# A change to a kernel

A Trainium2 kernel in Tile for eight cores. Each change is traced through the code before it is run; then its result is given, and at the end why.

## The reference

~~~python
import numpy as np
import jax
import jax.numpy as jnp
def _softmax(x, axis=-1):
    return jax.nn.softmax(x, axis=axis)
def _gelu(x):
    return jax.nn.gelu(x, approximate=True)
def _silu(x):
    return jax.nn.silu(x)
def _sigmoid(x):
    return jax.nn.sigmoid(x)
def _layernorm(x, axis=-1, eps=1e-05):
    m = jnp.mean(x, axis=axis, keepdims=True)
    v = jnp.var(x, axis=axis, keepdims=True)
    return (x - m) / jnp.sqrt(v + eps)
def _scatter_add(tgt, idx, src, axis=0):
    return tgt.at[idx].add(src)
def _segment_sum(src, seg, n):
    return jax.ops.segment_sum(src, seg, n)
kernel_name = 'mk_recurrent_d1_jaxref_r8_11203b'
def setup_float32(seed: int=0):
    np.random.seed(seed)
    _w = jnp.asarray
    def _L0_attn_setup():
        import jax, jax.numpy as jnp
        import numpy as np
        B, S, E, H = (2, 256, 512, 32)
        D = E // H
        ROPE_BASE = 10000.0
        MASK_VAL = -66504.0
        def _rope(x, cos, sin):
            x1, x2 = jnp.split(x, 2, axis=-1)
            return jnp.concatenate([x1 * cos - x2 * sin, x2 * cos + x1 * sin], axis=-1)
        key = jax.random.key(0)
        k1, k2, k3, k4, k5 = jax.random.split(key, 5)
        return {'hidden_states': jax.random.normal(k1, (B, S, E), dtype=jnp.float32), 'qkv_w': jax.random.normal(k2, (E, 3 * E), dtype=jnp.float32) * 0.02, 'qkv_b': jax.random.normal(k3, (3 * E,), dtype=jnp.float32) * 0.02, 'out_w': jax.random.normal(k4, (E, E), dtype=jnp.float32) * 0.02, 'out_b': jax.random.normal(k5, (E,), dtype=jnp.float32) * 0.02}
    _L0_attn_in = _L0_attn_setup()
    def _L0_ffn_setup():
        import jax, jax.numpy as jnp
        import numpy as np
        LORA_SCALE = 16.0 / jnp.sqrt(16.0)
        TOP_K = 2
        key = jax.random.key(0)
        k1, k2, k3, k4 = jax.random.split(key, 4)
        B_, S, D, O, E, R = (4, 256, 512, 512, 4, 16)
        x = jax.random.normal(k1, (B_, S, D), dtype=jnp.float32)
        router_w = jax.random.normal(k2, (E, D), dtype=jnp.float32) * 0.02
        A = jax.random.normal(k3, (E, R, D), dtype=jnp.float32) * 0.02
        B = jax.random.normal(k4, (O,), dtype=jnp.float32)
        B = jax.random.normal(k4, (E, O, R), dtype=jnp.float32) * 0.02
        return {'x': x, 'router_w': router_w, 'A': A, 'B': B}
    _L0_ffn_in = _L0_ffn_setup()
    _d = {'L0_attn_hidden_states': _L0_attn_in['hidden_states'], 'L0_attn_qkv_w': _L0_attn_in['qkv_w'], 'L0_attn_qkv_b': _L0_attn_in['qkv_b'], 'L0_attn_out_w': _L0_attn_in['out_w'], 'L0_attn_out_b': _L0_attn_in['out_b'], 'L0_ffn_router_w': _L0_ffn_in['router_w'], 'L0_ffn_A': _L0_ffn_in['A'], 'L0_ffn_B': _L0_ffn_in['B']}
    _x0 = _d['L0_attn_hidden_states']
    _d['L0_attn_hidden_states'] = jax.random.normal(jax.random.fold_in(jax.random.key(0), 1), (4, 256, 512), dtype=_x0.dtype)
    del _x0
    return _d
def reference_float32(L0_attn_hidden_states, L0_attn_qkv_w, L0_attn_qkv_b, L0_attn_out_w, L0_attn_out_b, L0_ffn_router_w, L0_ffn_A, L0_ffn_B):
    def _L0_attn_ref(hidden_states, qkv_w, qkv_b, out_w, out_b):
        import jax, jax.numpy as jnp
        import numpy as np
        B, S, E, H = (2, 256, 512, 32)
        D = E // H
        ROPE_BASE = 10000.0
        MASK_VAL = -66504.0
        def _rope(x, cos, sin):
            x1, x2 = jnp.split(x, 2, axis=-1)
            return jnp.concatenate([x1 * cos - x2 * sin, x2 * cos + x1 * sin], axis=-1)
        b, s, e = hidden_states.shape
        qkv = hidden_states @ qkv_w + qkv_b
        q, k, v = jnp.split(qkv, 3, axis=-1)
        q = q.reshape(b, s, H, D)
        k = k.reshape(b, s, H, D)
        v = v.reshape(b, s, H, D)
        half = D // 2
        inv_freq = 1.0 / ROPE_BASE ** (jnp.arange(0, half, dtype=jnp.float32) / half)
        ang = jnp.arange(s, dtype=jnp.float32)[:, None] * inv_freq[None, :]
        cos = jnp.cos(ang)[None, :, None, :]
        sin = jnp.sin(ang)[None, :, None, :]
        q = _rope(q, cos, sin)
        k = _rope(k, cos, sin)
        scale = 1.0 / jnp.sqrt(jnp.asarray(D, dtype=hidden_states.dtype))
        scores = jnp.einsum('bqhd,bkhd->bhqk', q, k) * scale
        causal = jnp.tril(jnp.ones((s, s), dtype=scores.dtype))
        scores = scores + (1.0 - causal) * MASK_VAL
        probs = jax.nn.softmax(scores, axis=-1)
        ctx = jnp.einsum('bhqk,bkhd->bqhd', probs, v).reshape(b, s, e)
        return ctx @ out_w + out_b
    def _L0_ffn_ref(x, router_w, A, B):
        import jax, jax.numpy as jnp
        import numpy as np
        LORA_SCALE = 16.0 / jnp.sqrt(16.0)
        TOP_K = 2
        D = x.shape[-1]
        flat = x.reshape(-1, D)
        logits = flat @ router_w.T
        topk_vals, topk_idx = jax.lax.top_k(logits, TOP_K)
        sparse = jnp.full_like(logits, -jnp.inf)
        rows = jnp.arange(logits.shape[0])[:, None]
        sparse = sparse.at[rows, topk_idx].set(topk_vals)
        gates = jax.nn.softmax(sparse, axis=-1)
        mid = jnp.einsum('tf,erf->ter', flat, A)
        all_deltas = jnp.einsum('ter,eor->teo', mid, B) * LORA_SCALE
        delta = jnp.einsum('te,teo->to', gates, all_deltas)
        return delta.reshape(*x.shape[:-1], -1)
    x = L0_attn_hidden_states
    xn = _layernorm(x, axis=-1)
    s = _L0_attn_ref(xn, L0_attn_qkv_w, L0_attn_qkv_b, L0_attn_out_w, L0_attn_out_b)
    g = _silu(_L0_ffn_ref(xn, L0_ffn_router_w, L0_ffn_A, L0_ffn_B))
    x = x + s * g
    return x
_drawn_inputs = setup_float32
def setup_float32(seed=0):
    import zlib
    import numpy as np
    out = dict(_drawn_inputs(seed))
    spreads = {}
    factors = {'L0_attn_qkv_w': 8.0,
     'L0_attn_qkv_b': 8.0,
     'L0_attn_out_w': 8.0,
     'L0_attn_out_b': 33.827,
     'L0_ffn_router_w': 8.0,
     'L0_ffn_A': 8.0,
     'L0_ffn_B': 8.0}
    for name, (base, spread) in spreads.items():
        noise = np.random.default_rng([zlib.crc32(name.encode()), seed]).standard_normal(out[name].shape)
        drawn = base * np.exp(spread * noise) if base else spread * noise
        out[name] = jnp.asarray(drawn.astype(out[name].dtype))
    for name, factor in factors.items():
        out[name] = (out[name] * factor).astype(out[name].dtype)
    return out
def setup_inputs():
    return {k: jnp.asarray(v).astype(jnp.bfloat16) for k, v in setup_float32(0).items()}
def reference(**inputs):
    out = reference_float32(**{k: v.astype(jnp.float32) for k, v in inputs.items()})
    return jax.tree.map(lambda v: v.astype(jnp.bfloat16), out)
~~~

## The kernel

This version passes the check below. Lines that stand in the diff are not repeated here, as marked.

~~~python
import numpy as np
import ml_dtypes
# ... lines 3 to 274 stand in the diff
            cc.wait_inc(recv, 16, acquire=[every[:]])
        ev = every[:].rearrange("p (b t) f -> p b t f", t=2)
        ob = out.rearrange("b (blk p) e -> p blk b e", p=64)
        nc.sync.dma_start(out=ob[:, 0, :, :], in_=ev[0:64, :, 0, :])
        nc.scalar.dma_start(out=ob[:, 3, :, :], in_=ev[64:128, :, 0, :])
        nc.sync.dma_start(out=ob[:, 1, :, :], in_=ev[0:64, :, 1, :])
        nc.scalar.dma_start(out=ob[:, 2, :, :], in_=ev[64:128, :, 1, :])
~~~

## The check

Each version is built for the chip and then run in the instruction-level simulator with its race detector on. The run must end, and the outputs must be finite and agree with the reference within bounds. A version can fail by a data race, a semaphore race, a deadlock, NaN or inf, wrong values, a read of memory that it has not written, or a refusal by the build. The simulator fills memory that was never written with NaN and refuses most reads of bytes that still belong to an earlier tile. Tile gives a tile its slot at its first write; tiles of one tag take their slots in the order in which the code first writes them, while other ready work may be reordered; a deadlock over slots is found when the kernel is built.

## Change 1, to the kernel above

~~~diff
--- before.py
+++ after.py
@@ -3,272 +3,306 @@
 import concourse.bass as bass
 import concourse.tile as tile
 from concourse import mybir
+from contextlib import ExitStack
 BF = mybir.dt.bfloat16
 F32 = mybir.dt.float32
 ALU = mybir.AluOpType
 ACT = mybir.ActivationFunctionType
 AX = mybir.AxisListType
+ET = mybir.EngineType
 C_SHIFT = 25.0
 def input_shard_spec():
     return {"L0_attn_hidden_states": (("core_a", "core_b"), None, None)}
+def _bf(a):
+    return np.ascontiguousarray(a, dtype=np.float32).astype(ml_dtypes.bfloat16)
+def _f32_as_bf(a):
+    return np.ascontiguousarray(a, dtype=np.float32).view(ml_dtypes.bfloat16)
 def _tables():
     inv = 1.0 / 10000.0 ** (np.arange(8) / 8.0)
     ang = np.arange(256)[:, None] * inv[None, :]
     cos, sin = np.cos(ang), np.sin(ang)
     full = np.concatenate([cos, cos, -sin, sin], axis=1).astype(np.float32)
+    p = np.arange(128)
     cst = np.zeros((128, 66), np.float32)
     cst[:, 0:32] = full[:128]
     cst[:, 32:64] = full[128:]
-    p = np.arange(128)
     cst[:, 64] = (p // 16) % 2 == 0
     cst[:, 65] = (p // 16) % 2 == 1
-    own_rope = np.zeros((2, 128, 32), np.float32)
-    mask = np.zeros((2, 128, 128), np.float32)
+    static = np.concatenate([_bf(np.eye(128)), _f32_as_bf(cst)], axis=1)
+    dyn = []
     k = np.arange(128)[:, None]
+    q = np.arange(64)[None, :]
     for h in range(2):
-        own_rope[h, :64] = full[64 * h:64 * h + 64]
-        own_rope[h, 64:] = full[128 + 64 * (1 - h):128 + 64 * (1 - h) + 64]
-        q = np.arange(64)[None, :]
-        mask[h, :, 0:64] = k <= 64 * h + q
-        mask[h, :, 64:128] = k <= 64 * (1 - h) + q
-    ident = np.eye(128, dtype=np.float32)
-    return cst, own_rope.reshape(256, 32), mask.reshape(256, 128), ident
+        rope = np.concatenate([full[64 * h:64 * h + 64], full[128 + 64 * (1 - h):192 + 64 * (1 - h)]], axis=0)
+        mask = np.concatenate([k <= 64 * h + q, k <= 64 * (1 - h) + q], axis=1).astype(np.float32)
+        dyn.append(np.concatenate([_bf(mask), _f32_as_bf(rope)], axis=1))
+    return static, np.concatenate(dyn, axis=0)
 def kernel(tc, ins, outs):
     nc = tc.nc
     out = outs[0]
     x = ins["L0_attn_hidden_states"]
-    Wqkv = ins["L0_attn_qkv_w"]
-    bqkv = ins["L0_attn_qkv_b"]
-    Wo = ins["L0_attn_out_w"]
-    bo = ins["L0_attn_out_b"]
-    rw = ins["L0_ffn_router_w"]
-    A = ins["L0_ffn_A"]
-    Bm = ins["L0_ffn_B"]
-    cst_np, own_np, mask_np, id_np = _tables()
-    bf = lambda a: np.ascontiguousarray(a).astype(ml_dtypes.bfloat16)
-    cst_d = nc.inline_tensor(cst_np, name="cst_f32")
-    own_d = nc.inline_tensor(own_np, name="own_rope")
-    mask_d = nc.inline_tensor(bf(mask_np), name="mask_bf")
-    id_d = nc.inline_tensor(bf(id_np), name="ident_bf")
-    from contextlib import ExitStack
+    wv = ins["L0_attn_qkv_w"][:, :].rearrange("(c p) n -> p c n", p=128)
+    static_np, dyn_np = _tables()
+    static_d = nc.inline_tensor(static_np, name="tab_static")
+    dyn_d = nc.inline_tensor(dyn_np, name="tab_dyn")
     with ExitStack() as es:
         sb = es.enter_context(tc.tile_pool(name="sb", bufs=1))
-        ps = es.enter_context(tc.tile_pool(name="ps", bufs=3, space=bass.MemoryType.PSUM))
-        po = es.enter_context(tc.tile_pool(name="po", bufs=2, space=bass.MemoryType.PSUM))
+        ps = es.enter_context(tc.tile_pool(name="ps", bufs=2, space=bass.MemoryType.PSUM))
+        pb = es.enter_context(tc.tile_pool(name="pb", bufs=4, space=bass.MemoryType.PSUM))
         def S2(name):
             return ps.tile([128, 1024], F32, tag="s", name=name)
-        def O1(name, shape, dt):
-            return po.tile(shape, dt, tag="o", name=name)
-        xs = sb.tile([128, 2, 512], BF, name="xs")
+        def B1(name, shape, dt):
+            return pb.tile(shape, dt, tag="b", name=name)
+        def T(shape, dt, name):
+            return sb.tile(shape, dt, name=name)
+        sched = es.enter_context(tc.manual_schedule(engines={ET.PE, ET.Activation, ET.DVE, ET.Pool, ET.SP}))
+        xs = T([128, 2, 512], BF, "xs")
         nc.sync.dma_start(out=xs[:], in_=x[0, :, :].rearrange("(t p) e -> p t e", p=128))
-        ident = sb.tile([128, 128], BF, name="ident")
-        nc.scalar.dma_start(out=ident[:], in_=id_d[:, :])
-        arw = sb.tile([68, 512], BF, name="arw")
-        nc.scalar.dma_start(out=arw[0:64, :], in_=A[:, :, :].rearrange("e r f -> (e r) f"))
-        nc.scalar.dma_start(out=arw[64:68, :], in_=rw[:, :])
-        w = sb.tile([128, 4, 1536], BF, name="w")
-        wv = Wqkv[:, :].rearrange("(c p) n -> p c n", p=128)
-        nc.scalar.dma_start(out=w[:, :, 512:1024], in_=wv[:, :, 512:1024])
-        cst = sb.tile([128, 66], F32, name="cst")
-        nc.scalar.dma_start(out=cst[:], in_=cst_d[:, :])
-        pid = nc.sync.partition_id()
-        h = pid % 2
-        xo = sb.tile([128, 512], BF, name="xo")
-        nc.sync.dma_start(out=xo[0:64, :], in_=x[0, bass.ds(h * 64, 64), :])
-        nc.sync.dma_start(out=xo[64:128, :], in_=x[0, bass.ds(192 - h * 64, 64), :])
-        nc.sync.dma_start(out=w[:, :, 0:512], in_=wv[:, :, 0:512])
-        nc.scalar.dma_start(out=w[:, :, 1024:1536], in_=wv[:, :, 1024:1536])
-        ownr = sb.tile([128, 32], F32, name="ownr")
-        nc.sync.dma_start(out=ownr[:], in_=own_d[bass.ds(h * 128, 128), :])
-        mask = sb.tile([128, 2, 64], BF, name="mask")
-        nc.sync.dma_start(out=mask[:].rearrange("p a b -> p (a b)"), in_=mask_d[bass.ds(h * 128, 128), :])
-        bias = sb.tile([128, 2048], BF, name="bias")
+        stt = T([128, 260], BF, "stt")
+        nc.sync.dma_start(out=stt[:], in_=static_d[:, :])
+        ident = stt[:, 0:128]
+        cst = stt[:, 128:260].bitcast(F32)
+        wk = [T([128, 4, 256], BF, f"wk{i}") for i in range(2)]
+        wq = [T([128, 4, 256], BF, f"wq{i}") for i in range(2)]
+        wvv = T([128, 4, 512], BF, "wvv")
+        wo = T([128, 4, 512], BF, "wo")
+        for i in range(2):
+            nc.sync.dma_start(out=wk[i][:], in_=wv[:, :, 512 + 256 * i:768 + 256 * i])
+            nc.sync.dma_start(out=wq[i][:], in_=wv[:, :, 256 * i:256 * i + 256])
+        nc.sync.dma_start(out=wvv[:], in_=wv[:, :, 1024:1536])
+        nc.sync.dma_start(out=wo[:], in_=ins["L0_attn_out_w"][:, :].rearrange("(c p) n -> p c n", p=128))
+        hP = nc.gpsimd.partition_id() % 2
+        xo = T([128, 512], BF, "xo")
+        nc.gpsimd.dma_start(out=xo[0:64, :], in_=x[0, bass.ds(hP * 64, 64), :])
+        nc.gpsimd.dma_start(out=xo[64:128, :], in_=x[0, bass.ds(192 - hP * 64, 64), :])
+        dyn = T([128, 192], BF, "dyn")
+        nc.gpsimd.dma_start(out=dyn[:], in_=dyn_d[bass.ds(hP * 128, 128), :])
+        mask = dyn[:, 0:128].rearrange("p (t q) -> p t q", t=2)
+        ropeq = dyn[:, 128:192].bitcast(F32)
+        wz = T([128, 512], BF, "wz")
+        nc.vector.memset(wz[:], 0.0)
+        bias = T([128, 2048], BF, "bias")
         nc.vector.memset(bias[:], 0.0)
-        nc.scalar.dma_start(out=bias[0:1, 0:1536], in_=bqkv[:].unsqueeze(0))
-        nc.scalar.dma_start(out=bias[0:1, 1536:2048], in_=bo[:].unsqueeze(0))
-        wo = sb.tile([128, 4, 512], BF, name="wo")
-        nc.sync.dma_start(out=wo[:], in_=Wo[:, :].rearrange("(c p) n -> p c n", p=128))
-        bb = sb.tile([128, 4, 64], BF, name="bb")
-        nc.scalar.dma_start(out=bb[:], in_=Bm[:, :, :].rearrange("e (p c) r -> p e (c r)", p=128))
-        bb2 = sb.tile([128, 4, 4, 16], BF, name="bb2")
-        nc.gpsimd.tensor_copy(out=bb2[:], in_=bb[:].rearrange("p e (c r) -> p c e r", c=4))
-        e0 = sb.tile([128, 128], BF, name="e0")
+        nc.gpsimd.dma_start(out=bias[0:1, 0:1536], in_=ins["L0_attn_qkv_b"][:].unsqueeze(0))
+        nc.gpsimd.dma_start(out=bias[0:1, 1536:2048], in_=ins["L0_attn_out_b"][:].unsqueeze(0))
+        arw = T([68, 512], BF, "arw")
+        nc.gpsimd.dma_start(out=arw[0:64, :], in_=ins["L0_ffn_A"][:, :, :].rearrange("e r f -> (e r) f"))
+        nc.gpsimd.dma_start(out=arw[64:68, :], in_=ins["L0_ffn_router_w"][:, :])
+        bb = T([128, 4, 64], BF, "bb")
+        nc.gpsimd.dma_start(out=bb[:], in_=ins["L0_ffn_B"][:, :, :].rearrange("e (p c) r -> p e (c r)", p=128))
+        hV = nc.vector.partition_id() % 2
+        e0 = T([128, 128], BF, "e0")
         nc.gpsimd.memset(e0[:], 0.0)
         nc.gpsimd.memset(e0[0:1, :], 1.0)
-        ones = sb.tile([128, 128], BF, name="ones")
+        ones = T([128, 128], BF, "ones")
         nc.gpsimd.memset(ones[:], 1.0)
-        vaug = sb.tile([128, 2, 32, 17], BF, name="vaug")
+        vaug = T([128, 2, 32, 17], BF, "vaug")
         nc.gpsimd.memset(vaug[:, :, :, 16:17], 1.0)
-        pt_lo = sb.tile([128, 32, 128], BF, name="pt_lo")
-        pt_hi = sb.tile([128, 32, 128], BF, name="pt_hi")
+        pt_lo = T([128, 32, 128], BF, "pt_lo")
+        pt_hi = T([128, 32, 128], BF, "pt_hi")
         nc.gpsimd.memset(pt_hi[:, :, 0:64], 0.0)
-        shift = sb.tile([128, 1], F32, name="shift")
-        nc.vector.memset(shift[:], -C_SHIFT)
-        warm = sb.tile([128, 1], F32, name="warm")
-        nc.scalar.activation(out=warm[:], in_=shift[:], func=ACT.Exp)
-        mv = sb.tile([128, 3, 2], F32, name="mv")
-        xt3 = [xs[:, 0, :], xs[:, 1, :], xo[:]]
-        rstd = sb.tile([128, 3], F32, name="rstd")
-        veps = sb.tile([128, 3], F32, name="veps")
-        mhalf = sb.tile([128, 2], F32, name="mhalf")
-        nc.gpsimd.memset(mhalf[:], -0.5)
-        for i in range(3):
-            st = sb.tile([128, 6], F32, name=f"st{i}")
-            nc.vector.bn_stats(out=st[:], in_=xt3[i])
-            nc.vector.bn_aggr(out=mv[:, i, :], in_=st[:])
-        for lo, hi in ((0, 2), (2, 3)):
-            nc.gpsimd.tensor_scalar(out=veps[:, lo:hi], in0=mv[:, lo:hi, 1], scalar1=1e-5, scalar2=None, op0=ALU.add)
-            nc.gpsimd.tensor_tensor(out=rstd[:, lo:hi], in0=veps[:, lo:hi], in1=mhalf[:, 0:hi - lo], op=ALU.pow)
-        xn = sb.tile([128, 3, 512], BF, name="xn")
-        for i in range(3):
-            nc.vector.tensor_scalar(out=xn[:, i, :], in0=xt3[i], scalar1=mv[:, i, 0:1], scalar2=rstd[:, i:i + 1],
+        lg = T([128, 8], F32, "lg")
+        nc.vector.memset(lg[:], -3e38)
+        epst = T([128, 2], F32, "epst")
+        nc.vector.memset(epst[:, 0:1], 1e-5)
+        nc.vector.memset(epst[:, 1:2], -C_SHIFT)
+        warm = T([128, 2], F32, "warm")
+        nc.scalar.activation(out=warm[:, 0:1], in_=epst[:, 0:1], func=ACT.Sqrt)
+        wp = B1("warmp", [128, 512], F32)
+        for i in range(11):
+            nc.tensor.matmul(wp[:], lhsT=wz[:, 0:128], rhs=wz[:], start=True, stop=True)
+        mv = T([128, 3, 2], F32, "mv")
+        sd = T([128, 3], F32, "sd")
+        rstd = T([128, 3], F32, "rstd")
+        xn = T([128, 2, 512], BF, "xn")
+        xnT = T([128, 4, 2, 128], BF, "xnT")
+        stats = [T([128, 6], F32, f"st{i}") for i in range(3)]
+        def ln_stats(i, src):
+            nc.vector.bn_stats(out=stats[i][:], in_=src)
+            nc.vector.bn_aggr(out=mv[:, i, :], in_=stats[i][:])
+            nc.scalar.activation(out=sd[:, i:i + 1], in_=mv[:, i, 1:2], func=ACT.Sqrt, bias=epst[:, 0:1])
+        def ln_apply(i):
+            nc.vector.reciprocal(out=rstd[:, i:i + 1], in_=sd[:, i:i + 1])
+            nc.vector.tensor_scalar(out=xn[:, i, :], in0=xs[:, i, :], scalar1=mv[:, i, 0:1], scalar2=rstd[:, i:i + 1],
                                     op0=ALU.subtract, op1=ALU.mult)
-        def transp(src, n, name, eng, rows=128, cols=128):
-            t = O1(name, [128, 4, 128], BF)
-            for c in range(n):
-                nc.tensor.transpose(t[0:cols, c, 0:rows], src(c), ident[0:rows, 0:rows])
+        def transp(srcs, name, rows=128, cols=128):
+            t = B1(name, [128, 4, 128], BF)
+            for c, s in enumerate(srcs):
+                nc.tensor.transpose(t[0:cols, c, 0:rows], s, ident[0:rows, 0:rows])
             return t
-        xnT = sb.tile([128, 4, 3, 128], BF, name="xnT")
-        xoT = sb.tile([128, 4, 128], BF, name="xoT")
-        arT = sb.tile([128, 4, 68], BF, name="arT")
-        bT = sb.tile([64, 512], BF, name="bT")
-        t = transp(lambda c: arw[:, c * 128:(c + 1) * 128], 4, "tar", None, rows=68)
-        nc.vector.tensor_copy(out=arT[:], in_=t[:, :, 0:68])
-        for i in range(3):
-            t = transp(lambda c: xn[:, i, c * 128:(c + 1) * 128], 4, f"txn{i}", None)
+        ln_stats(0, xs[:, 0, :])
+        ln_stats(1, xs[:, 1, :])
+        for i in range(2):
+            ln_apply(i)
+            t = transp([xn[:, i, c * 128:(c + 1) * 128] for c in range(4)], f"txn{i}")
             nc.scalar.copy(out=xnT[:, :, i, :], in_=t[:])
-        t = transp(lambda c: xo[:, c * 128:(c + 1) * 128], 4, "txo", None)
-        nc.vector.tensor_copy(out=xoT[:], in_=t[:])
-        def proj(i, col, name):
-            t = S2(name)
+        xqT = T([128, 4, 128], BF, "xqT")
+        nc.vector.tensor_copy(out=xqT[:, :, 0:64], in_=xnT[:, :, 0, bass.ds(hV * 64, 64)])
+        nc.vector.tensor_copy(out=xqT[:, :, 64:128], in_=xnT[:, :, 1, bass.ds(64 - hV * 64, 64)])
+        ln_stats(2, xo[:])
+        nc.vector.reciprocal(out=rstd[:, 2:3], in_=sd[:, 2:3])
+        nc.scalar.activation(out=warm[:, 1:2], in_=epst[:, 0:1], func=ACT.Exp)
+        KT = [T([128, 2, 256], BF, f"KT{i}") for i in range(2)]
+        QT = [T([128, 2, 2, 128], BF, f"QT{i}") for i in range(2)]
+        def proj(xT, wt, bcol, name):
+            t = B1(name, [128, 512], F32)
             for c in range(4):
-                nc.tensor.matmul(t[:, 0:512], lhsT=xnT[:, c, i, :], rhs=w[:, c, col:col + 512], start=(c == 0), stop=False)
-            nc.tensor.matmul(t[:, 0:512], lhsT=e0[:], rhs=bias[:, col:col + 512], start=False, stop=True)
+                nc.tensor.matmul(t[:, 0:256], lhsT=xT(c), rhs=wt[:, c, :], start=(c == 0), stop=False)
+            nc.tensor.matmul(t[:, 0:256], lhsT=e0[:], rhs=bias[:, bcol:bcol + 256], start=False, stop=True)
             return t
-        KT = sb.tile([128, 4, 2, 128], BF, name="KT")
-        QT = sb.tile([128, 4, 2, 128], BF, name="QT")
         def rope(t, tab, name):
-            cosb = tab[:, 0:16].unsqueeze(1).to_broadcast([128, 32, 16])
-            t1 = sb.tile([128, 32, 16], F32, name=f"t1{name}")
-            t2 = sb.tile([128, 32, 16], F32, name=f"t2{name}")
-            ro = sb.tile([128, 512], BF, name=f"ro{name}")
-            pv = t[:, 0:512].rearrange("p (h d) -> p h d", d=16)
-            nc.vector.tensor_tensor(out=t1[:], in0=pv, in1=cosb, op=ALU.mult)
+            t1 = T([128, 256], F32, f"t1{name}")
+            t2 = T([128, 16, 16], F32, f"t2{name}")
+            ro = T([128, 256], BF, f"ro{name}")
+            pv = t[:, 0:256].rearrange("p (h d) -> p h d", d=16)
+            nc.vector.tensor_tensor(out=t1[:].rearrange("p (h d) -> p h d", d=16), in0=pv,
+                                    in1=tab[:, 0:16].unsqueeze(1).to_broadcast([128, 16, 16]), op=ALU.mult)
             for s in range(2):
-                sinb = tab[:, 16 + 8 * s:24 + 8 * s].unsqueeze(1).to_broadcast([128, 32, 8])
-                nc.vector.tensor_tensor(out=t2[:, :, 8 * s:8 * s + 8], in0=pv[:, :, 8 - 8 * s:16 - 8 * s], in1=sinb, op=ALU.mult)
-            nc.gpsimd.tensor_tensor(out=ro[:], in0=t1[:].rearrange("p h d -> p (h d)"), in1=t2[:].rearrange("p h d -> p (h d)"), op=ALU.add)
+                nc.vector.tensor_tensor(out=t2[:, :, 8 * s:8 * s + 8], in0=pv[:, :, 8 - 8 * s:16 - 8 * s],
+                                        in1=tab[:, 16 + 8 * s:24 + 8 * s].unsqueeze(1).to_broadcast([128, 16, 8]), op=ALU.mult)
+            nc.gpsimd.tensor_tensor(out=ro[:], in0=t1[:], in1=t2[:].rearrange("p h d -> p (h d)"), op=ALU.add)
             return ro
+        ros = []
         for i in range(2):
-            t = proj(i, 512, f"kp{i}")
-            ro = rope(t, cst[:, 32 * i:32 * i + 32], f"k{i}")
-            tt = transp(lambda c: ro[:, c * 128:(c + 1) * 128], 4, f"tk{i}", None)
-            nc.scalar.copy(out=KT[:, :, i, :], in_=tt[:])
-        t = proj(2, 0, "qp")
-        ro = rope(t, ownr[:], "q")
-        tt = transp(lambda c: ro[:, c * 128:(c + 1) * 128], 4, "tq", None)
-        for s in range(2):
-            nc.scalar.activation(out=QT[:, :, s, :], in_=tt[:], func=ACT.Copy, scale=cst[:, 64 + s:65 + s])
-        for i in range(2):
-            t = proj(i, 1024, f"vp{i}")
-            nc.scalar.copy(out=vaug[:, i, :, 0:16], in_=t[:, 0:512].rearrange("p (h d) -> p h d", d=16))
-        for jp in range(2):
-            for gp in range(2):
-                t = S2(f"slo{jp}{gp}")
-                for gi in range(2):
-                    for ji in range(2):
-                        g, j = gp * 2 + gi, jp * 2 + ji
-                        nc.tensor.matmul(t[:, ji * 512 + gi * 256:ji * 512 + gi * 256 + 256],
-                                         lhsT=KT[32 * j:32 * j + 32, g, 0, :],
-                                         rhs=QT[32 * j:32 * j + 32, g, :, :].rearrange("p s q -> p (s q)"),
-                                         start=(gi == 0), stop=True, skip_group_check=True)
-                dst = pt_lo[:].rearrange("p (g j s) q -> p j g (s q)", g=4, j=4, s=2)
-                nc.scalar.activation(out=dst[:, jp * 2:jp * 2 + 2, gp * 2:gp * 2 + 2, :],
-                                     in_=t[:].rearrange("p (j g x) -> p j g x", j=2, g=2),
-                                     func=ACT.Exp, bias=shift[:], scale=0.25)
-                for ji in range(2):
-                    hv = pt_lo[:].rearrange("p (g j s) q -> p j g s q", g=4, j=4, s=2)[:, jp * 2 + ji, gp * 2:gp * 2 + 2, :, 0:64]
-                    mb = mask[:, 0, :].unsqueeze(1).unsqueeze(1).to_broadcast([128, 2, 2, 64])
-                    nc.vector.tensor_tensor(out=hv, in0=hv, in1=mb, op=ALU.mult)
-        for jp in range(2):
-            t = S2(f"shi{jp}")
-            for g in range(4):
+            r = []
+            for tk in range(2):
+                t = proj(lambda c: xnT[:, c, tk, :], wk[i], 512 + 256 * i, f"kp{i}{tk}")
+                r.append(rope(t, cst[:, 32 * tk:32 * tk + 32], f"k{i}{tk}"))
+            t = proj(lambda c: xqT[:, c, :], wq[i], 256 * i, f"qp{i}")
+            r.append(rope(t, ropeq, f"q{i}"))
+            ros.append(r)
+        def v_proj(i):
+            t = B1(f"vp{i}", [128, 512], F32)
+            for c in range(4):
+                nc.tensor.matmul(t[:], lhsT=xnT[:, c, i, :], rhs=wvv[:, c, :], start=(c == 0), stop=False)
+            nc.tensor.matmul(t[:], lhsT=e0[:], rhs=bias[:, 1024:1536], start=False, stop=True)
+            nc.scalar.copy(out=vaug[:, i, :, 0:16], in_=t[:].rearrange("p (h d) -> p h d", d=16))
+        def kq_T(i):
+            t = B1(f"tk{i}", [128, 2, 256], BF)
+            for tk in range(2):
+                for g in range(2):
+                    nc.tensor.transpose(t[:, g, tk * 128:tk * 128 + 128], ros[i][tk][:, g * 128:g * 128 + 128], ident)
+            nc.scalar.copy(out=KT[i][:], in_=t[:])
+            t = B1(f"tq{i}", [128, 2, 256], BF)
+            for g in range(2):
+                nc.tensor.transpose(t[:, g, 0:128], ros[i][2][:, g * 128:g * 128 + 128], ident)
+            for s in range(2):
+                nc.scalar.activation(out=QT[i][:, :, s, :], in_=t[:, :, 0:128], func=ACT.Copy, scale=cst[:, 64 + s:65 + s])
+        def scores_lo(i, jp):
+            t = S2(f"slo{i}{jp}")
+            for gi in range(2):
                 for ji in range(2):
                     j = jp * 2 + ji
-                    nc.tensor.matmul(t[:, ji * 512 + g * 128:ji * 512 + g * 128 + 128],
-                                     lhsT=KT[32 * j:32 * j + 32, g, 1, :],
-                                     rhs=QT[32 * j:32 * j + 32, g, :, 64:128],
-                                     start=(g == 0), stop=True, skip_group_check=True)
+                    nc.tensor.matmul(t[:, ji * 512 + gi * 256:ji * 512 + gi * 256 + 256],
+                                     lhsT=KT[i][32 * j:32 * j + 32, gi, 0:128],
+                                     rhs=QT[i][32 * j:32 * j + 32, gi, :, :].rearrange("p s q -> p (s q)"),
+                                     start=(gi == 0), stop=True, skip_group_check=True)
+            v = pt_lo[:].rearrange("p (g j s) q -> p j g (s q)", g=4, j=4, s=2)[:, jp * 2:jp * 2 + 2, i * 2:i * 2 + 2, :]
+            nc.scalar.activation(out=v, in_=t[:].rearrange("p (j g x) -> p j g x", j=2, g=2), func=ACT.Exp,
+                                 bias=epst[:, 1:2], scale=0.25)
             for ji in range(2):
-                j = jp * 2 + ji
-                hv = pt_hi[:].rearrange("p (g j s) q -> p j g s q", g=4, j=4, s=2)[:, j, :, :, 64:128]
-                nc.scalar.activation(out=hv, in_=t[:, ji * 512:ji * 512 + 512].rearrange("p (g s x) -> p g s x", g=4, s=2),
-                                     func=ACT.Exp, bias=shift[:], scale=0.25)
-                mb = mask[:, 1, :].unsqueeze(1).unsqueeze(1).to_broadcast([128, 4, 2, 64])
+                hv = pt_lo[:].rearrange("p (g j s) q -> p j g s q", g=4, j=4, s=2)[:, jp * 2 + ji, i * 2:i * 2 + 2, :, 0:64]
+                mb = mask[:, 0, :].unsqueeze(1).unsqueeze(1).to_broadcast([128, 2, 2, 64])
                 nc.vector.tensor_tensor(out=hv, in0=hv, in1=mb, op=ALU.mult)
-        tb = transp(lambda c: bb2[:, c, :, :].rearrange("p e r -> p (e r)"), 4, "tbb", None, cols=64)
-        nc.vector.tensor_copy(out=bT[:].rearrange("k (p c) -> k c p", c=4), in_=tb[0:64, :, :])
-        f = S2("ffn")
+        def scores_hi(i, jp):
+            t = S2(f"shi{i}{jp}")
+            for gi in range(2):
+                for ji in range(2):
+                    j = jp * 2 + ji
+                    nc.tensor.matmul(t[:, ji * 512 + gi * 128:ji * 512 + gi * 128 + 128],
+                                     lhsT=KT[i][32 * j:32 * j + 32, gi, 128:256],
+                                     rhs=QT[i][32 * j:32 * j + 32, gi, :, 64:128],
+                                     start=(gi == 0), stop=True, skip_group_check=True)
+            for ji in range(2):
+                hv = pt_hi[:].rearrange("p (g j s) q -> p j g s q", g=4, j=4, s=2)[:, jp * 2 + ji, i * 2:i * 2 + 2, :, 64:128]
+                nc.scalar.activation(out=hv, in_=t[:, ji * 512:ji * 512 + 256].rearrange("p (g s q) -> p g s q", g=2, s=2),
+                                     func=ACT.Exp, bias=epst[:, 1:2], scale=0.25)
+                mb = mask[:, 1, :].unsqueeze(1).unsqueeze(1).to_broadcast([128, 2, 2, 64])
+                nc.vector.tensor_tensor(out=hv, in0=hv, in1=mb, op=ALU.mult)
+        ctx = T([128, 32, 16], BF, "ctx")
+        def pv(half):
+            o = B1(f"pv{half}", [128, 16, 17], F32)
+            for hh in range(16):
+                hd = half * 16 + hh
+                nc.tensor.matmul(o[:, hh, :], lhsT=pt_lo[:, hd, :], rhs=vaug[:, 0, hd, :], start=True, stop=False)
+                nc.tensor.matmul(o[:, hh, :], lhsT=pt_hi[:, hd, :], rhs=vaug[:, 1, hd, :], start=False, stop=True)
+            rz = T([128, 16], F32, f"rz{half}")
+            nc.vector.reciprocal(out=rz[:], in_=o[:, :, 16])
+            nc.vector.tensor_tensor(out=ctx[:, half * 16:half * 16 + 16, :], in0=o[:, :, 0:16],
+                                    in1=rz[:].unsqueeze(2).to_broadcast([128, 16, 16]), op=ALU.mult)
+        arT = T([128, 4, 68], BF, "arT")
+        xoT = T([128, 4, 128], BF, "xoT")
+        bT = T([64, 512], BF, "bT")
+        bb2 = T([128, 4, 4, 16], BF, "bb2")
+        nc.gpsimd.tensor_copy(out=bb2[:], in_=bb[:].rearrange("p e (c r) -> p c e r", c=4))
+        v_proj(0)
+        kq_T(0)
+        scores_lo(0, 0)
+        scores_lo(0, 1)
+        kq_T(1)
+        scores_hi(0, 0)
+        scores_hi(0, 1)
+        v_proj(1)
+        scores_lo(1, 0)
+        t = transp([arw[:, c * 128:(c + 1) * 128] for c in range(4)], "tar", rows=68)
+        nc.vector.tensor_copy(out=arT[:], in_=t[:, :, 0:68])
+        t = transp([xo[:, c * 128:(c + 1) * 128] for c in range(4)], "txo")
+        nc.vector.tensor_copy(out=xoT[:], in_=t[:])
+        pv(0)
+        scores_lo(1, 1)
+        f = B1("ffn", [128, 512], F32)
         for c in range(4):
             nc.tensor.matmul(f[:, 0:68], lhsT=xoT[:, c, :], rhs=arT[:, c, :], start=(c == 0), stop=(c == 3))
         for c in range(4):
-            nc.tensor.matmul(f[:, 512:580], lhsT=ones[:], rhs=arT[:, c, :], start=(c == 0), stop=(c == 3))
-        md = sb.tile([128, 68], F32, name="md")
-        nc.vector.tensor_scalar(out=md[:], in0=f[:, 512:580], scalar1=mv[:, 2, 0:1], scalar2=None, op0=ALU.mult)
+            nc.tensor.matmul(f[:, 128:196], lhsT=ones[:], rhs=arT[:, c, :], start=(c == 0), stop=(c == 3))
+        t = transp([bb2[:, c, :, :].rearrange("p e r -> p (e r)") for c in range(4)], "tbb", cols=64)
+        nc.vector.tensor_copy(out=bT[:].rearrange("k (p c) -> k c p", c=4), in_=t[0:64, :, :])
+        md = T([128, 68], F32, "md")
+        nc.vector.tensor_scalar(out=md[:], in0=f[:, 128:196], scalar1=mv[:, 2, 0:1], scalar2=None, op0=ALU.mult)
         nc.vector.tensor_tensor(out=md[:], in0=f[:, 0:68], in1=md[:], op=ALU.subtract)
-        lg = sb.tile([128, 8], F32, name="lg")
-        nc.vector.memset(lg[:], -3e38)
         nc.vector.tensor_scalar(out=lg[:, 0:4], in0=md[:, 64:68], scalar1=rstd[:, 2:3], scalar2=None, op0=ALU.mult)
-        top = sb.tile([128, 8], F32, name="top")
+        top = T([128, 8], F32, "top")
         nc.vector.max(out=top[:], in_=lg[:])
-        dlt = sb.tile([128, 4], F32, name="dlt")
+        dlt = T([128, 4], F32, "dlt")
         nc.vector.tensor_scalar(out=dlt[:], in0=lg[:, 0:4], scalar1=top[:, 0:1], scalar2=None, op0=ALU.subtract)
-        eg = sb.tile([128, 4], F32, name="eg")
+        eg = T([128, 4], F32, "eg")
         nc.scalar.activation(out=eg[:], in_=dlt[:], func=ACT.Exp)
-        sel = sb.tile([128, 4], F32, name="sel")
+        scores_hi(1, 0)
+        sel = T([128, 4], F32, "sel")
         nc.vector.tensor_scalar(out=sel[:], in0=lg[:, 0:4], scalar1=top[:, 1:2], scalar2=None, op0=ALU.is_ge)
         nc.vector.tensor_tensor(out=eg[:], in0=eg[:], in1=sel[:], op=ALU.mult)
-        gs = sb.tile([128, 1], F32, name="gs")
+        gs = T([128, 1], F32, "gs")
         nc.vector.tensor_reduce(out=gs[:], in_=eg[:], axis=AX.X, op=ALU.add)
         nc.vector.reciprocal(out=gs[:], in_=gs[:])
         nc.vector.tensor_scalar(out=gs[:], in0=gs[:], scalar1=rstd[:, 2:3], scalar2=2.0, op0=ALU.mult, op1=ALU.mult)
         nc.vector.tensor_scalar(out=eg[:], in0=eg[:], scalar1=gs[:], scalar2=None, op0=ALU.mult)
-        gm = sb.tile([128, 64], BF, name="gm")
+        gm = T([128, 64], BF, "gm")
         nc.vector.tensor_tensor(out=gm[:].rearrange("p (e r) -> p e r", e=4), in0=md[:, 0:64].rearrange("p (e r) -> p e r", e=4),
                                 in1=eg[:].unsqueeze(2).to_broadcast([128, 4, 16]), op=ALU.mult)
-        tg = O1("tg", [128, 512], BF)
-        nc.tensor.transpose(tg[0:64, 0:128], gm[:], ident[:])
-        gmT = sb.tile([64, 128], BF, name="gmT")
+        scores_hi(1, 1)
+        tg = B1("tg", [128, 512], BF)
+        nc.tensor.transpose(tg[0:64, 0:128], gm[:], ident)
+        gmT = T([64, 128], BF, "gmT")
         nc.vector.tensor_copy(out=gmT[:], in_=tg[0:64, 0:128])
-        dl = S2("delta")
-        nc.tensor.matmul(dl[:, 0:512], lhsT=gmT[:], rhs=bT[:], start=True, stop=True)
-        th = sb.tile([128, 512], F32, name="th")
-        nc.scalar.activation(out=th[:], in_=dl[:, 0:512], func=ACT.Tanh)
-        gate = sb.tile([128, 512], F32, name="gate")
-        nc.vector.scalar_tensor_tensor(out=gate[:], in0=th[:], scalar=1.0, in1=dl[:, 0:512], op0=ALU.add, op1=ALU.mult)
-        ctx = sb.tile([128, 32, 16], BF, name="ctx")
-        for half in range(2):
-            o = O1(f"pv{half}", [128, 16, 17], F32)
-            for hh in range(16):
-                hd = half * 16 + hh
-                nc.tensor.matmul(o[:, hh, :], lhsT=pt_lo[:, hd, :], rhs=vaug[:, 0, hd, :], start=True, stop=False)
-                nc.tensor.matmul(o[:, hh, :], lhsT=pt_hi[:, hd, :], rhs=vaug[:, 1, hd, :], start=False, stop=True)
-            rz = sb.tile([128, 16], F32, name=f"rz{half}")
-            nc.vector.reciprocal(out=rz[:], in_=o[:, :, 16])
-            nc.vector.tensor_tensor(out=ctx[:, half * 16:half * 16 + 16, :], in0=o[:, :, 0:16],
-                                    in1=rz[:].unsqueeze(2).to_broadcast([128, 16, 16]), op=ALU.mult)
-        tt = transp(lambda c: ctx[:].rearrange("p h d -> p (h d)")[:, c * 128:(c + 1) * 128], 4, "tctx", None)
-        ctxT = sb.tile([128, 4, 128], BF, name="ctxT")
-        nc.scalar.copy(out=ctxT[:], in_=tt[:])
-        s = S2("sout")
+        pv(1)
+        dl = B1("delta", [128, 512], F32)
+        nc.tensor.matmul(dl[:], lhsT=gmT[:], rhs=bT[:], start=True, stop=True)
+        th = T([128, 512], F32, "th")
+        nc.scalar.activation(out=th[:], in_=dl[:], func=ACT.Tanh)
+        gate = T([128, 512], F32, "gate")
+        t = transp([ctx[:].rearrange("p h d -> p (h d)")[:, c * 128:(c + 1) * 128] for c in range(4)], "tctx")
+        ctxT = T([128, 4, 128], BF, "ctxT")
+        nc.scalar.copy(out=ctxT[:], in_=t[:])
+        nc.vector.scalar_tensor_tensor(out=gate[:], in0=th[:], scalar=1.0, in1=dl[:], op0=ALU.add, op1=ALU.mult)
+        s = B1("sout", [128, 512], F32)
         for c in range(4):
-            nc.tensor.matmul(s[:, 0:512], lhsT=ctxT[:, c, :], rhs=wo[:, c, :], start=(c == 0), stop=False)
-        nc.tensor.matmul(s[:, 0:512], lhsT=e0[:], rhs=bias[:, 1536:2048], start=False, stop=True)
-        sg = sb.tile([128, 512], BF, name="sg")
-        nc.vector.tensor_tensor(out=sg[:], in0=s[:, 0:512], in1=gate[:], op=ALU.mult)
-        y = sb.tile([128, 512], BF, name="y")
+            nc.tensor.matmul(s[:], lhsT=ctxT[:, c, :], rhs=wo[:, c, :], start=(c == 0), stop=False)
+        nc.tensor.matmul(s[:], lhsT=e0[:], rhs=bias[:, 1536:2048], start=False, stop=True)
+        sg = T([128, 512], BF, "sg")
+        nc.vector.tensor_tensor(out=sg[:], in0=s[:], in1=gate[:], op=ALU.mult)
+        y = T([128, 512], BF, "y")
         nc.vector.tensor_tensor(out=y[:], in0=sg[:], in1=xo[:], op=ALU.add)
-        every = sb.tile([128, 8, 512], BF, name="every")
+        every = T([128, 8, 512], BF, "every")
         with tc.collective(replica_groups=[list(range(8))], shared_outs=[every[:]], sems=1) as cc:
             (recv,) = cc.sems
             cc.remote_dma_broadcast_einops(every[:], y[:], remote_sem=recv, repeat="R p f -> S p R f")
~~~

### Trace

1. The hunk, in order.
- Tables: one bf16 array `static_np` (identity plus f32 bits) and one `dyn_np` (mask plus own-rope bits).
- Pools: `ps` tag "s" drops to bufs=2 of two banks; `pb` tag "b" gets bufs=4 of one bank; `T` wraps `sb.tile`.
- `tc.manual_schedule` over PE, Activation, DVE, Pool and SP.
- Loads: weights split into `wk`, `wq`, `wvv`, `wo` on sync; dynamic and small loads on gpsimd.
- Warm-up: `wz`, eleven matmuls into `warmp`, `epst` for eps and shift.
- Layernorm: Sqrt on ScalarE plus `reciprocal`; two tiles instead of three; `xqT` copied from `xnT` with register offsets.
- K and Q projections by halves of 16 heads, then `kq_T`, `scores_lo`, `scores_hi` and `pv` in an interleaved written order.
- `ffn` shares one bank; `delta` and `sout` move to tag "b". The collective tail is unchanged where printed.

2. Tables. `stt` is `[128, 260]`: 128 identity columns and 66 floats as 132 bf16 columns, total 260. `stt[:, 128:260].bitcast(F32)` starts at byte 256, a multiple of 4, and gives 66 columns. `dyn` is 128 + 64 = 192; its f32 view also starts at byte 256. Rows: for h=1, `full[64:128]` then `full[128:192]`, matching `xo` rows 64..127 and 192-64=128..191. Mask row h=1: `k <= 64 + q` and `k <= q`, correct for those tokens. Do the low halves of floats, read as bf16, form NaN patterns? About one in 256 would. They are moved only by same-dtype DMA copies and consumed only through the F32 view, so no arithmetic sees them as bf16. A finiteness test on the bytes of a DMA itself is not visible in the printed lines; this remains a small risk.

3. PSUM space. `ps`: 2 × 4096 bytes = 4 banks. `pb`: largest tile `[128, 512]` F32 = 2048 bytes, 4 banks. Total 8 of 8 banks per partition, 16 KiB, exactly what the Trainium skill's PSUM page gives. `[128, 16, 17]` F32 is 1088 bytes and `[128, 2, 256]` bf16 is 1024; each fits one bank.

4. Slots of tag "b" under fixed order. First writes, all on PE: warmp, txn0, txn1, kp00, kp01, qp0, kp10, kp11, qp1, vp0, tk0, tq0, tk1, tq1, vp1, tar, txo, pv0, ffn, tbb, tg, pv1, delta, tctx, sout. It is enough for a tile that the ones four and more places earlier are released, since at most three then hold slots. For kp01 (fifth) that reaches to warmp, which has no reader. Counting on: for qp0 to txn0, for kp10 to txn1, and for kp11 to kp00. `kp00` is read only by its rope, written before that projection. Middle: for pv0 it reaches to tq1, whose readers are the two QT copies inside `kq_T(1)`, earlier. Late: for delta it reaches to ffn, whose last reader is `in0=f[:, 0:68]`, before `scores_hi(1, 0)`. For sout it reaches to tg, read by the `gmT` copy before `pv(1)`. `delta` itself is read until `gate`, after tctx, but nothing later needs its slot. Every release lies earlier in written order.

5. Tag "s": slo00, slo01, shi00, shi01, slo10, slo11, shi10, shi11. Each needs the tile two before; its Exp reads are inside that helper call. Can the five program orders cross? Each instruction waits only on producers and releases written earlier, so the written order is a valid completion order and no cycle exists. Example: DVE's `rstd` reciprocal for i=0 waits for the ScalarE Sqrt emitted in `ln_stats(0)`, and ScalarE's following Sqrt waits for `bn_aggr` 1, which precedes that reciprocal on DVE.

6. Layernorm. `sd = sqrt(var + epst[:, 0:1])` with 1e-5 written by `memset(epst[:, 0:1], 1e-5)`. The reciprocal gives rstd. `ln_stats(2, xo[:])` fills mv and sd column 2 before `rstd[:, 2:3]`. `xo` is written whole by two gpsimd DMAs. Does any Sqrt follow the Exp warm-up? None does.

7. `xqT`. For h=0: tile 0 columns 0..63 and tile 1 columns 64..127, tokens 0..63 and 192..255. For h=1: tile 0 64..127 and tile 1 0..63, tokens 64..127 and 128..191. Both agree with `xo`. The largest offset plus 64 is 128, in bounds. hV belongs to the vector engine that issues the copy, and hP to the gpsimd queue that issues its DMAs. Both source tiles are filled by `nc.scalar.copy(out=xnT[:, :, i, :]...)` before.

8. Heads. For half i, group gi, partition p, the head is 16i + 8gi + p//16, with j=p//32 and s=(p//16)%2. `pt_lo` is viewed as `(g j s)` with slice `i*2:i*2+2`, so head 8(2i+gi)+2j+s: equal. First trip i=0, jp=0 writes j 0..1, g 0..1; last i=1, jp=1 writes j 2..3, g 2..3. Weight columns `512 + 256 * i` and `256 * i` match the bias columns.

9. Score banks. `ji * 512` selects bank ji, and row tile j=jp*2+ji is fixed per bank within a tile. Could two row tiles write one bank together? In slo00 bank 0 sees only j=0 and bank 1 only j=1, and a reused slot waits for the Exp reads. Flags: gi=0 starts and clears the bank, gi=1 with start False finds its own columns clear and overwrites, the rule of the Trainium skill's PSUM page. For shi, columns gi*128 up to 256 are written and `ji * 512:ji * 512 + 256` is read, so nothing unwritten is touched.

10. Reads of partly written tiles. `tq` writes and reads `0:128` of each g; `tar` reads `0:68`; `tbb` reads partitions 0..63; `tg` reads `[0:64, 0:128]`. `KT` copies all of tk, written by four transposes with bf16 in and out. `pt_hi` columns 0:64 are zeroed on gpsimd and 64:128 filled by Exp. `lg` is filled with -3e38 before `nc.vector.max`.

11. `pv(0)` reads heads 0..15 of both pt tiles and both halves of vaug. `scores_lo(0, *)`, `scores_hi(0, *)`, `v_proj(0)` and `v_proj(1)` all stand before it. `pv(1)` follows `scores_hi(1, 1)`. Each head's start then accumulate pair is adjacent, so a later start clears only finished heads' bits.

12. `ffn` in one bank. The second group's start clears bits after the first group's c=3 matmul, and nothing accumulates onto `f[:, 0:68]` afterwards. DVE reads one PSUM input per instruction in `md`, `gate` and `sg`. Legal operands: gpsimd touches only SBUF in rope (`t1`, `t2`, `ro`) and bb2.

13. SBUF: the weights shrink in tile size only; the main additions are wz and xqT, far below the limit. Names passed to `T` differ everywhere. How the builder derives a tag when a helper returns the tile is not printed; distinct names are given in each call.

14. Tail: `y` is complete before the collective and the output DMAs follow `wait_inc`. The middle is left to the unchanged lines; no new wait or clear is printed.

15. Weighing. The riskiest new access is the register-offset read into `xqT`, closed by the offsets 0 and 64 in step 7. The fixed per-engine order is the riskiest structural change, closed by the slot list in steps 4 and 5. Remaining doubt is builder behaviour around bit-packed tables and the manual order. The forecast is a pass.

Verdict before the run: it passes the check (chance of passing: 73 in 100).

### Result

The version produced NaN or inf.

~~~text
concourse.bass_interp.WorkerFailure: Worker process crashed during simulation: 1 (exit code 1), 2 (exit code 1), 3 (exit code 1), 4 (exit code 1), 5 (exit code 1), 6 (exit code 1), 7 (exit code 1), 8 (exit code 1)
Worker 1 raised bass_rust.NonfiniteError: tab_static has 68 nan elements, 0.2043269230769231%
(The other workers' errors are in this exception's `raised`, and on stderr.)
~~~

## Trying a fix

Step 2 saw the NaN patterns and left a finiteness test open. The message is that test: 68 bf16 elements of `tab_static`, 0.2043 percent of 128 × 260 = 33280, from `_f32_as_bf`. `tab_dyn` packs rope likewise. Declaring both tables F32 supplies finite words: mask and identity pairs cannot be NaN.

~~~diff
--- before.py
+++ after.py
@@ -16,6 +16,6 @@
 def _bf(a):
     return np.ascontiguousarray(a, dtype=np.float32).astype(ml_dtypes.bfloat16)
-def _f32_as_bf(a):
-    return np.ascontiguousarray(a, dtype=np.float32).view(ml_dtypes.bfloat16)
+def _bf_as_f32(a):
+    return _bf(a).view(np.float32)
 def _tables():
     inv = 1.0 / 10000.0 ** (np.arange(8) / 8.0)
@@ -29,5 +29,5 @@
     cst[:, 64] = (p // 16) % 2 == 0
     cst[:, 65] = (p // 16) % 2 == 1
-    static = np.concatenate([_bf(np.eye(128)), _f32_as_bf(cst)], axis=1)
+    static = np.concatenate([_bf_as_f32(np.eye(128)), cst], axis=1)
     dyn = []
     k = np.arange(128)[:, None]
@@ -36,5 +36,5 @@
         rope = np.concatenate([full[64 * h:64 * h + 64], full[128 + 64 * (1 - h):192 + 64 * (1 - h)]], axis=0)
         mask = np.concatenate([k <= 64 * h + q, k <= 64 * (1 - h) + q], axis=1).astype(np.float32)
-        dyn.append(np.concatenate([_bf(mask), _f32_as_bf(rope)], axis=1))
+        dyn.append(np.concatenate([_bf_as_f32(mask), rope], axis=1))
     return static, np.concatenate(dyn, axis=0)
 def kernel(tc, ins, outs):
@@ -59,8 +59,8 @@
         xs = T([128, 2, 512], BF, "xs")
         nc.sync.dma_start(out=xs[:], in_=x[0, :, :].rearrange("(t p) e -> p t e", p=128))
-        stt = T([128, 260], BF, "stt")
+        stt = T([128, 130], F32, "stt")
         nc.sync.dma_start(out=stt[:], in_=static_d[:, :])
-        ident = stt[:, 0:128]
-        cst = stt[:, 128:260].bitcast(F32)
+        ident = stt[:, 0:64].bitcast(BF)
+        cst = stt[:, 64:130]
         wk = [T([128, 4, 256], BF, f"wk{i}") for i in range(2)]
         wq = [T([128, 4, 256], BF, f"wq{i}") for i in range(2)]
@@ -76,8 +76,8 @@
         nc.gpsimd.dma_start(out=xo[0:64, :], in_=x[0, bass.ds(hP * 64, 64), :])
         nc.gpsimd.dma_start(out=xo[64:128, :], in_=x[0, bass.ds(192 - hP * 64, 64), :])
-        dyn = T([128, 192], BF, "dyn")
+        dyn = T([128, 96], F32, "dyn")
         nc.gpsimd.dma_start(out=dyn[:], in_=dyn_d[bass.ds(hP * 128, 128), :])
-        mask = dyn[:, 0:128].rearrange("p (t q) -> p t q", t=2)
-        ropeq = dyn[:, 128:192].bitcast(F32)
+        mask = dyn[:, 0:64].bitcast(BF).rearrange("p (t q) -> p t q", t=2)
+        ropeq = dyn[:, 64:96]
         wz = T([128, 512], BF, "wz")
         nc.vector.memset(wz[:], 0.0)
~~~

Pairs of bf16 zeros and ones read as F32 are 0, 0x00003F80, 0x3F800000 or 0x3F803F80, all finite, and the rope floats are plain values. Sizes stay 520 and 384 bytes per partition. The new risk is `bitcast(BF)` from a wider dtype, which must double the last dimension. The first run stopped at the table, so a fault in the manual order or in the later arithmetic could still be hidden. A pass is more likely than not. Chance of passing: 77 in 100.

The patched version passed the check.

The run confirms that the message came from the bf16 view in which the tables were read, and that `bitcast(BF)` on F32 tiles and the manual order pass; the patched version was not run on a chip. It only quiets the check: the table bytes and each compute instruction's view stay as before, and only the DMAs' views change, from bf16 to F32. It gives up nothing of the change and adds no order. No run tested the `dyn` edits alone, so their need is not proven.

## Why change 1 failed

The message fits the simulator's rule: the source that a plain DMA reads is tested for finiteness in the dtype of the view through which it is read. Here the DMA reads `static_d[:, :]` with no bitcast, so in bf16. Before the change `cst_d` and `own_d` were float32 inline tensors, and only mask and identity were bf16.

On a chip only the checker objects: same-dtype copies move the bytes, and arithmetic reads them through the F32 view.

The trace in hindsight. Step 2 asked "Do the low halves of floats, read as bf16, form NaN patterns?", answered "About one in 256 would", and then leaned on "no arithmetic sees them as bf16", leaving the finiteness test as "a small risk".

The count was never formed. The cos and sin columns give 128 × 64 = 8192 low halves, so one in 256 suggests about 32 NaN patterns in `static_np`. The message counts 68, about one in 120. The estimate takes the low halves as evenly spread, but a cosine just below 1, such as 0x3F7FFFFF at row 1 of the slowest frequency, has a low half of all ones. Some NaN was close to certain, and only the checker's reach was in doubt. `_tables` could have been evaluated from the printed code.

Step 15 mentions "bit-packed tables" as remaining doubt but ranks the `xqT` offsets as riskiest. The pass of the patched version bears out steps 4, 5 and 7 as far as the check reaches: neither the slots, the manual order nor the offsets hid a second fault.

To carry over. When a change packs float32 bits into a bf16 table, count the low halves that read as NaN in the dtype of the view through which each DMA or instruction reads them, since the simulator tests the source of a plain DMA in that dtype. Packing bf16 pairs whose float32 patterns are finite avoids that objection.
